# Relational graph attention layer with residual and layer normalization

A Trainium2 kernel in raw Bass, and a series of changes to it. Each change is traced through the code, then its result is given.

The kernel first projects 49 node tiles through 15 weight blocks on the tensor engine, adds the biases on the vector engine and stores K, V and Q tables in DRAM from the sync queue. Two loops of 782 edge tiles follow. The first gathers K and Q rows, forms the scores and keeps a running maximum per segment in `max_tab`; the second forms the exponentials and scatter-adds weighted V rows and denominators into `sum_tab`, with duplicate segments of a tile combined through a matmul with `eq`. A last loop over node tiles divides, sums over the five relations, adds bias and residual, and normalizes. Every engine runs its own stream, all buffers are single copies except `x_sb`, `stage` and the four projection banks, and only counted semaphores order the streams.

## The reference

~~~python
import numpy as np
import jax
import jax.numpy as jnp
def _softmax(x, axis=-1):
    return jax.nn.softmax(x, axis=axis)
def _gelu(x):
    return jax.nn.gelu(x, approximate=True)
def _silu(x):
    return jax.nn.silu(x)
def _sigmoid(x):
    return jax.nn.sigmoid(x)
def _layernorm(x, axis=-1, eps=1e-05):
    m = jnp.mean(x, axis=axis, keepdims=True)
    v = jnp.var(x, axis=axis, keepdims=True)
    return (x - m) / jnp.sqrt(v + eps)
def _scatter_add(tgt, idx, src, axis=0):
    return tgt.at[idx].add(src)
def _segment_sum(src, seg, n):
    return jax.ops.segment_sum(src, seg, n)
kernel_name = 'mk_gnn_resnorm_d1_gnn_r8_258065'
def setup_inputs(seed: int=0):
    np.random.seed(seed)
    _w = jnp.asarray
    def _rec_inputs():
        import jax
        import jax.numpy as jnp
        _gk = jax.random.key(seed)
        x = -0.0003713 + 1 * jax.random.normal(jax.random.fold_in(_gk, 1), (6250, 256), jnp.float32)
        src = jax.random.randint(jax.random.fold_in(_gk, 2), (100000,), 0, 6250, jnp.int32)
        dst = jax.random.randint(jax.random.fold_in(_gk, 3), (100000,), 0, 6250, jnp.int32)
        _o = jnp.argsort(dst, stable=True)
        src = src[_o]
        dst = dst[_o]
        edge_type_5 = jax.random.randint(jax.random.fold_in(_gk, 12), (100000,), 0, 5, jnp.int32)
        return (x, src, dst, edge_type_5)
    x, src, dst, edge_type_5 = _rec_inputs()
    def _L0_gnn_setup():
        import jax, jax.numpy as jnp
        import numpy as np
        N = 6250
        E = 100000
        IN = 256
        HEADS = 4
        OUT = 64
        R = 5
        HD = HEADS * OUT
        key = jax.random.key(seed)
        ks = jax.random.split(key, 10)
        x = jax.random.normal(ks[0], (N, IN), jnp.float32)
        src = jax.random.randint(ks[1], (E,), 0, N, jnp.int32)
        dst = jax.random.randint(ks[2], (E,), 0, N, jnp.int32)
        edge_index = jnp.stack([src, dst])
        edge_type = jax.random.randint(ks[3], (E,), 0, R, jnp.int32)
        wlim = float(np.sqrt(6.0 / (IN + HD)))
        blim = float(1.0 / np.sqrt(IN))
        Wq = jax.random.uniform(ks[4], (R, IN, HD), jnp.float32, -wlim, wlim)
        Wk = jax.random.uniform(ks[5], (R, IN, HD), jnp.float32, -wlim, wlim)
        Wv = jax.random.uniform(ks[6], (R, IN, HD), jnp.float32, -wlim, wlim)
        bq = jax.random.uniform(ks[7], (R, HD), jnp.float32, -blim, blim)
        bk = jax.random.uniform(ks[8], (R, HD), jnp.float32, -blim, blim)
        bv = jax.random.uniform(ks[9], (R, HD), jnp.float32, -blim, blim)
        bias = jnp.zeros((HD,), jnp.float32)
        return {'x': x, 'edge_index': edge_index, 'edge_type': edge_type, 'Wq': Wq, 'bq': bq, 'Wk': Wk, 'bk': bk, 'Wv': Wv, 'bv': bv, 'bias': bias}
    _L0_gnn_all = _L0_gnn_setup()
    _L0_gnn_in = {k: v for k, v in _L0_gnn_all.items() if k in ('Wq', 'bq', 'Wk', 'bk', 'Wv', 'bv', 'bias')}
    del _L0_gnn_all
    return {'x': x, 'src': src, 'dst': dst, 'edge_type_5': edge_type_5, 'L0_gnn_Wq': _L0_gnn_in['Wq'], 'L0_gnn_bq': _L0_gnn_in['bq'], 'L0_gnn_Wk': _L0_gnn_in['Wk'], 'L0_gnn_bk': _L0_gnn_in['bk'], 'L0_gnn_Wv': _L0_gnn_in['Wv'], 'L0_gnn_bv': _L0_gnn_in['bv'], 'L0_gnn_bias': _L0_gnn_in['bias']}
def reference(x, src, dst, edge_type_5, L0_gnn_Wq, L0_gnn_bq, L0_gnn_Wk, L0_gnn_bk, L0_gnn_Wv, L0_gnn_bv, L0_gnn_bias):
    import jax
    import jax.numpy as jnp
    def _L0_gnn_ref(x, edge_index, edge_type, Wq, bq, Wk, bk, Wv, bv, bias):
        import jax, jax.numpy as jnp
        import numpy as np
        N = 6250
        E = 100000
        IN = 256
        HEADS = 4
        OUT = 64
        R = 5
        HD = HEADS * OUT
        scale = OUT ** (-0.5)
        Q = (jnp.einsum('nc,rch->rnh', x, Wq) + bq[:, None, :]).reshape(R, N, HEADS, OUT)
        K = (jnp.einsum('nc,rch->rnh', x, Wk) + bk[:, None, :]).reshape(R, N, HEADS, OUT)
        V = (jnp.einsum('nc,rch->rnh', x, Wv) + bv[:, None, :]).reshape(R, N, HEADS, OUT)
        src, dst = (edge_index[0], edge_index[1])
        q_i = Q[edge_type, dst]
        k_j = K[edge_type, src]
        v_j = V[edge_type, src]
        score = jnp.sum(q_i * k_j, axis=-1) * scale
        seg = dst * R + edge_type
        m = jax.ops.segment_max(score, seg, num_segments=N * R)
        e = jnp.exp(score - m[seg])
        s = jax.ops.segment_sum(e, seg, num_segments=N * R)
        alpha = e / s[seg]
        out = jax.ops.segment_sum(v_j * alpha[..., None], dst, num_segments=N)
        return out.reshape(N, HD) + bias
    edge_index = jnp.stack([src, dst])
    x = _layernorm(x + _L0_gnn_ref(x, edge_index, edge_type_5, L0_gnn_Wq, L0_gnn_bq, L0_gnn_Wk, L0_gnn_bk, L0_gnn_Wv, L0_gnn_bv, L0_gnn_bias), axis=-1)
    return x
_drawn_inputs = setup_inputs
def setup_inputs(seed=0):
    import zlib
    import numpy as np
    out = dict(_drawn_inputs(seed))
    spreads = {'L0_gnn_bias': (0.0, 0.1)}
    factors = {'L0_gnn_bq': 3.653, 'L0_gnn_bk': 8.0}
    for name, (base, spread) in spreads.items():
        noise = np.random.default_rng([zlib.crc32(name.encode()), seed]).standard_normal(out[name].shape)
        drawn = base * np.exp(spread * noise) if base else spread * noise
        out[name] = jnp.asarray(drawn.astype(out[name].dtype))
    for name, factor in factors.items():
        out[name] = (out[name] * factor).astype(out[name].dtype)
    return out
~~~

## The kernel

This version passes the check below.

~~~python
from contextlib import ExitStack
import concourse.bass as bass
from concourse import mybir
P = 128
def gnn_kernel(nc, x, src, dst, etype, Wq, bq, Wk, bk, Wv, bv, bias, out):
    f32, i32 = mybir.dt.float32, mybir.dt.int32
    ALU, ACT, AX = mybir.AluOpType, mybir.ActivationFunctionType, mybir.AxisListType
    N, C = x.shape
    R = Wq.shape[0]
    H, D = 4, C // 4
    E = src.shape[0]
    T = -(-E // P)
    FULL = E // T
    REST = E - FULL * T
    KC = C // P
    SEG = N * R
    TRASH = SEG + 1
    ROWS = -(-(TRASH + P) // (6 * P)) * 6 * P
    FILLS = 6
    W = C + H
    NT = -(-N // P)
    LASTN = N - (NT - 1) * P
    UNITS = 3 * R
    CH = 2 * C
    NCH = -(-UNITS // 2)
    NB = 4
    BIG = 3.0e38
    EPS = 1e-5
    SCALE = float(D) ** -0.5
    k_tab = nc.dram_tensor("k_tab", (SEG, C), f32).ap()
    v_tab = nc.dram_tensor("v_tab", (SEG, C), f32).ap()
    q_tab = nc.dram_tensor("q_tab", (SEG, C), f32).ap()
    max_tab = nc.dram_tensor("max_tab", (ROWS, H), f32).ap()
    sum_tab = nc.dram_tensor("sum_tab", (ROWS, W), f32).ap()
    sum_rows = sum_tab[0:SEG, :].rearrange("(n r) w -> n (r w)", r=R)
    tabs = [t.rearrange("(n r) c -> n (r c)", r=R) for t in (k_tab, v_tab, q_tab)]
    ctx = ExitStack()
    with ctx:
        def sb(name, shape, dt=f32):
            return ctx.enter_context(nc.sbuf_tensor(name, shape, dt))
        def pb(name, shape, dt=f32):
            return ctx.enter_context(nc.psum_tensor(name, shape, dt))
        def sem(name):
            return ctx.enter_context(nc.semaphore(name))
        w_sb = sb("w_sb", [P, KC, UNITS, C])
        b_sb = sb("b_sb", [P, UNITS, C])
        bias_sb = sb("bias_sb", [P, C])
        x_sb = sb("x_sb", [P, 2, C])
        xT_sb = sb("xT_sb", [P, KC, P])
        stage = sb("stage", [P, 2, UNITS * C])
        ident = sb("ident", [P, P])
        before = sb("before", [P, P])
        trash = sb("trash", [P, 1])
        part_i = sb("part_i", [P, 1], i32)
        low = sb("low", [P, ROWS // P * H])
        zero = sb("zero", [P, ROWS // P // FILLS * W])
        src_i = sb("src_i", [P, T], i32)
        dst_i = sb("dst_i", [P, T], i32)
        typ_i = sb("typ_i", [P, T], i32)
        typ_f = sb("typ_f", [P, T])
        tmp_f = sb("tmp_f", [P, T])
        seg_f = sb("seg_f", [P, T])
        ix_all = sb("ix_all", [P, T, 3], i32)
        scat_all = sb("scat_all", [P, T], i32)
        scores = sb("scores", [P, T, H])
        ix = sb("ix", [P, 4], i32)
        key = sb("key", [P, 1])
        kt = sb("kt", [P, C])
        qt = sb("qt", [P, C])
        prod = sb("prod", [P, C])
        eq = sb("eq", [P, P])
        pen = sb("pen", [P, P])
        junk = sb("junk", [P, P])
        dup = sb("dup", [P, 1])
        first = sb("first", [P, 1])
        scat_f = sb("scat_f", [P, 1])
        sc = sb("sc", [P, H])
        masked = sb("masked", [P, H, P])
        m_old = sb("m_old", [P, H])
        m_tile = sb("m_tile", [P, H])
        m_new = sb("m_new", [P, H])
        diff = sb("diff", [P, H])
        pay = sb("pay", [P, W])
        tot = sb("tot", [P, W])
        fin_in = sb("fin_in", [P, R, W])
        fin_x = sb("fin_x", [P, C])
        rden = sb("rden", [P, R, H])
        wnum = sb("wnum", [P, R, C])
        y = sb("y", [P, C])
        stats = sb("stats", [P, 6])
        mv = sb("mv", [P, 2])
        std = sb("std", [P, 1])
        eps_t = sb("eps_t", [P, 1])
        rstd = sb("rstd", [P, 1])
        o_sb = sb("o_sb", [P, C])
        xT_ps = pb("xT_ps", [P, KC * P])
        banks = [pb(f"proj_ps{i}", [P, CH]) for i in range(NB)]
        key_ps = pb("key_ps", [P, P])
        srow_ps = pb("srow_ps", [P, H, P])
        tot_ps = pb("tot_ps", [P, W])
        s_const = sem("s_const")
        s_pool = sem("s_pool")
        s_init = sem("s_init")
        s_w = sem("s_w")
        s_edges = sem("s_edges")
        s_x = [sem("s_x0"), sem("s_x1")]
        s_xT = sem("s_xT")
        s_xTc = sem("s_xTc")
        s_proj = sem("s_proj")
        s_bank = sem("s_bank")
        s_tab = [sem("s_tab0"), sem("s_tab1")]
        s_dve = sem("s_dve")
        s_ix = sem("s_ix")
        s_kt, s_qt, s_mt = sem("s_kt"), sem("s_qt"), sem("s_mt")
        s_key = sem("s_key")
        s_krow = sem("s_krow")
        s_sc = sem("s_sc")
        s_srow = sem("s_srow")
        s_mnew = sem("s_mnew")
        s_mout = sem("s_mout")
        s_chA = sem("s_chA")
        s_ixB = sem("s_ixB")
        s_vB, s_mB = sem("s_vB"), sem("s_mB")
        s_diff = sem("s_diff")
        s_exp = sem("s_exp")
        s_pay = sem("s_pay")
        s_tot = sem("s_tot")
        s_totc = sem("s_totc")
        s_add = sem("s_add")
        s_chB = sem("s_chB")
        s_fin, s_finx, s_var, s_std, s_o, s_out, s_chF = (sem("s_fin"), sem("s_finx"), sem("s_var"), sem("s_std"), sem("s_o"),
                                                  sem("s_out"), sem("s_chF"))
        class Chain:
            def __init__(self, eng, sem, base=0):
                self.eng, self.sem, self.base, self.n = eng, sem, base, 0
            def __call__(self, ins, apart=False):
                self.n += 1
                ins.then_inc(self.sem, 1)
                self.eng.wait_ge(self.sem, self.base + self.n)
                if apart:
                    self.eng.nop(nofuse=True)
        def signal(eng, ins, sem, value):
            ins.then_inc(sem, 1)
            eng.wait_ge(sem, value)
        def wait_apart(eng, sem, value):
            eng.wait_ge(sem, value)
            eng.nop(nofuse=True)
        block = ctx.enter_context(nc.Block())
        LA, LB, LF = 13, 2, 8
        @block.gpsimd
        def _(pool):
            c = Chain(pool, s_pool)
            c(nc.gpsimd.memset(ident[:], 0.0))
            c(nc.gpsimd.affine_select(out=ident[:], in_=ident[:], compare_op=ALU.not_equal, fill=1.0,
                                      base=0, pattern=[[-1, P]], channel_multiplier=1))
            c(nc.gpsimd.memset(before[:], 1.0))
            c(nc.gpsimd.affine_select(out=before[:], in_=before[:], compare_op=ALU.is_gt, fill=0.0,
                                      base=0, pattern=[[-1, P]], channel_multiplier=1))
            c(nc.gpsimd.iota(part_i[:], [[1, 1]], base=TRASH, channel_multiplier=1))
            nc.gpsimd.memset(eps_t[:], EPS).then_inc(s_const, 1)
            pool.wait_ge(s_init, 5)
            pool.dma_start(max_tab.rearrange("(p g) h -> p (g h)", p=P), low[:]).then_inc(s_mout, 16)
            for f in range(FILLS):
                pool.dma_start(sum_tab.rearrange("(p f g) w -> p f (g w)", p=P, f=FILLS)[:, f, :],
                               zero[:]).then_inc(s_add, 16)
            pool.wait_ge(s_tab[0], 48 * (NT // 2 + 1))
            pool.wait_ge(s_tab[1], 48 * (NT // 2))
            with pool.Fori(0, T) as t:
                wait_apart(pool, s_ix, t + 1)
                pool.indirect_dma_start(kt[:], None, k_tab,
                                        bass.IndirectOffsetOnAxis(ap=ix[:, 0:1], axis=0)).then_inc(s_kt, 16)
                pool.indirect_dma_start(qt[:], None, q_tab,
                                        bass.IndirectOffsetOnAxis(ap=ix[:, 1:2], axis=0)).then_inc(s_qt, 16)
                wait_apart(pool, s_mout, 16 * (t + 1))
                pool.indirect_dma_start(m_old[:], None, max_tab,
                                        bass.IndirectOffsetOnAxis(ap=ix[:, 2:3], axis=0)).then_inc(s_mt, 16)
                wait_apart(pool, s_mnew, t + 1)
                pool.indirect_dma_start(max_tab, bass.IndirectOffsetOnAxis(ap=ix[:, 3:4], axis=0),
                                        m_new[:], None).then_inc(s_mout, 16)
            with pool.Fori(0, T) as t:
                wait_apart(pool, s_ixB, t + 1)
                pool.indirect_dma_start(kt[:], None, v_tab,
                                        bass.IndirectOffsetOnAxis(ap=ix[:, 0:1], axis=0)).then_inc(s_vB, 16)
                pool.wait_ge(s_mout, 16 * (T + 1))
                pool.indirect_dma_start(m_old[:], None, max_tab,
                                        bass.IndirectOffsetOnAxis(ap=ix[:, 2:3], axis=0)).then_inc(s_mB, 16)
                wait_apart(pool, s_totc, t + 1)
                wait_apart(pool, s_add, 16 * (t + FILLS))
                pool.indirect_dma_start(sum_tab, bass.IndirectOffsetOnAxis(ap=ix[:, 3:4], axis=0),
                                        tot[:], None, compute_op=ALU.add).then_inc(s_add, 16)
        @block.sync
        def _(sp):
            for j, w in enumerate((Wk, Wv, Wq)):
                for k in range(KC):
                    sp.dma_start(w_sb[:, k, j * R:(j + 1) * R, :],
                                 w[:, k * P:(k + 1) * P, :].rearrange("r p c -> p r c")).then_inc(s_w, 16)
            for j, b in enumerate((bk, bv, bq)):
                sp.dma_start(b_sb[:, j * R:(j + 1) * R, :].rearrange("p r c -> p (r c)"),
                             b.rearrange("(o r) c -> o (r c)", o=1).broadcast_to([P, R * C])).then_inc(s_w, 16)
            sp.dma_start(bias_sb[:], bias.rearrange("(o c) -> o c", o=1).broadcast_to([P, C])).then_inc(s_w, 16)
            sp.wait_ge(s_init, 3)
            for a, v in ((src_i, src), (dst_i, dst), (typ_i, etype)):
                sp.dma_start(a[0:FULL, :], v[0:FULL * T].rearrange("(p t) -> p t", t=T)).then_inc(s_edges, 16)
                sp.dma_start(a[FULL:FULL + 1, 0:REST],
                             v[FULL * T:E].rearrange("(p t) -> p t", p=1)).then_inc(s_edges, 16)
            def load(t, n, slot, wait):
                if wait is not None:
                    sp.wait_ge(s_xT, wait)
                sp.dma_start(x_sb[0:n, slot, :], x[bass.ds(t * P, n), :]).then_inc(s_x[slot], 16)
            def store(t, n, slot):
                sp.wait_ge(s_bank, NB + NCH * (t + 1))
                for j in range(3):
                    sp.dma_start(tabs[j][bass.ds(t * P, n), :],
                                 stage[0:n, slot, j * R * C:(j + 1) * R * C]).then_inc(s_tab[slot], 16)
            load(0, P, 0, None)
            load(1, P, 1, None)
            with sp.Fori(0, NT // 2 - 1) as i:
                for u in range(2):
                    store(2 * i + u, P, u)
                    load(2 * i + u + 2, P, u, 2 * i + u + 1)
            store(NT - 3, P, 0)
            load(NT - 1, LASTN, 0, NT - 2)
            store(NT - 2, P, 1)
            store(NT - 1, LASTN, 0)
            sp.wait_ge(s_add, 16 * (T + FILLS))
            def finish(t, n):
                sp.wait_ge(s_o, t + 1)
                sp.dma_start(fin_in[0:n, :, :].rearrange("p r w -> p (r w)"),
                             sum_rows[bass.ds(t * P, n), :]).then_inc(s_fin, 16)
                sp.dma_start(fin_x[0:n, :], x[bass.ds(t * P, n), :]).then_inc(s_finx, 16)
                sp.wait_ge(s_o, t + 2)
                sp.dma_start(out[bass.ds(t * P, n), :], o_sb[0:n, :]).then_inc(s_out, 16)
                wait_apart(sp, s_out, 16 * (t + 1))
            with sp.Fori(0, NT - 1) as t:
                finish(t, P)
            finish(NT - 1, LASTN)
        @block.tensor
        def _(pe):
            pe.wait_ge(s_const, 1)
            pe.wait_ge(s_w, 16 * (3 * KC + 4))
            def project(t, n, slot, loads):
                pe.wait_ge(s_x[slot], loads)
                pe.wait_ge(s_xTc, t + 1)
                for k in range(KC):
                    last = nc.tensor.transpose(xT_ps[:, k * P:k * P + n], x_sb[0:n, slot, k * P:(k + 1) * P],
                                               ident[0:n, 0:n])
                last.then_inc(s_xT, 1)
                pe.wait_ge(s_xTc, t + 2)
                for c in range(NCH):
                    w = min(CH, UNITS * C - c * CH)
                    pe.wait_ge(s_bank, NCH * t + c + 1)
                    for k in range(KC):
                        last = nc.tensor.matmul(banks[c % NB][0:n, 0:w], xT_sb[:, k, 0:n],
                                                w_sb[:, k, :, :].rearrange("p u c -> p (u c)")[:, c * CH:c * CH + w],
                                                start=(k == 0), stop=(k == KC - 1))
                    last.then_inc(s_proj, 1)
            with pe.Fori(0, NT // 2) as i:
                for u in range(2):
                    project(2 * i + u, P, u, 16 * (i + 1))
            project(NT - 1, LASTN, 0, 16 * (NT // 2 + 1))
            with pe.Fori(0, T) as t:
                pe.wait_ge(s_key, t + 1)
                nc.tensor.transpose(key_ps[:], key[:, 0:1].broadcast_to([P, P]), ident[:]).then_inc(s_krow, 1)
                pe.wait_ge(s_sc, t + 1)
                for h in range(H):
                    last = nc.tensor.transpose(srow_ps[:, h, :], sc[:, h:h + 1].broadcast_to([P, P]), ident[:])
                last.then_inc(s_srow, 1)
            with pe.Fori(0, T) as t:
                pe.wait_ge(s_key, T + t + 1)
                nc.tensor.transpose(key_ps[:], key[:, 0:1].broadcast_to([P, P]), ident[:]).then_inc(s_krow, 1)
                pe.wait_ge(s_pay, t + 1)
                nc.tensor.matmul(tot_ps[:], eq[:], pay[:], start=True, stop=True).then_inc(s_tot, 1)
        @block.scalar
        def _(act):
            act.wait_ge(s_init, 5)
            def copy_xT(t, n):
                act.wait_ge(s_xT, t + 1)
                act.wait_ge(s_proj, NCH * t + NCH)
                nc.scalar.copy(xT_sb[:, :, 0:n], xT_ps[:, :].rearrange("p (k n) -> p k n", n=P)[:, :, 0:n]
                               ).then_inc(s_xTc, 1)
            with act.Fori(0, NT - 1) as t:
                copy_xT(t, P)
            copy_xT(NT - 1, LASTN)
            with act.Fori(0, T) as t:
                act.wait_ge(s_diff, t + 1)
                nc.scalar.activation(pay[:, C:W], diff[:], ACT.Exp).then_inc(s_exp, 1)
            with act.Fori(0, NT) as t:
                act.wait_ge(s_var, t + 1)
                nc.scalar.activation(std[:], mv[:, 1:2], ACT.Sqrt, bias=eps_t[:]).then_inc(s_std, 1)
        @block.vector
        def _(dve):
            nc.vector.memset(src_i[:], 0).then_inc(s_init, 1)
            nc.vector.memset(dst_i[:], N).then_inc(s_init, 1)
            nc.vector.memset(typ_i[:], 0).then_inc(s_init, 1)
            nc.vector.memset(low[:], -BIG).then_inc(s_init, 1)
            nc.vector.memset(zero[:], 0.0).then_inc(s_init, 1)
            nc.vector.memset(stage[:, 0, 0:1], 0.0).then_inc(s_bank, NB)
            nc.vector.memset(xT_sb[:, 0, 0:1], 0.0).then_inc(s_xTc, 1)
            nc.vector.memset(stage[:, 0, 1:2], 0.0).then_inc(s_proj, NCH)
            nc.vector.memset(mv[:], 0.0).then_inc(s_o, 1)
            nc.vector.memset(fin_in[:], 0.0)
            dve.wait_ge(s_const, 1)
            dve.wait_ge(s_w, 16 * (3 * KC + 4))
            def stage_tile(t, n, slot, stored):
                if stored is not None:
                    dve.wait_ge(s_tab[slot], stored)
                for c in range(NCH):
                    w = min(CH, UNITS * C - c * CH)
                    dve.wait_ge(s_proj, NCH * t + NCH + c + 1)
                    last = nc.vector.tensor_tensor(stage[0:n, slot, c * CH:c * CH + w], banks[c % NB][0:n, 0:w],
                                                   b_sb[0:n, :, :].rearrange("p u c -> p (u c)")[:, c * CH:c * CH + w],
                                                   ALU.add)
                    last.then_inc(s_bank, 1)
            stage_tile(0, P, 0, None)
            stage_tile(1, P, 1, None)
            with dve.Fori(1, NT // 2) as i:
                for u in range(2):
                    stage_tile(2 * i + u, P, u, 48 * i)
            stage_tile(NT - 1, LASTN, 0, 48 * (NT // 2))
            dve.wait_ge(s_edges, 16 * 6)
            c = Chain(dve, s_dve)
            c(nc.vector.tensor_copy(typ_f[:], typ_i[:]))
            c(nc.vector.tensor_copy(tmp_f[:], src_i[:]))
            c(nc.vector.scalar_tensor_tensor(out=tmp_f[:], in0=tmp_f[:], scalar=float(R), in1=typ_f[:],
                                             op0=ALU.mult, op1=ALU.add))
            c(nc.vector.tensor_copy(ix_all[:, :, 0], tmp_f[:]))
            c(nc.vector.tensor_copy(tmp_f[:], dst_i[:]))
            c(nc.vector.scalar_tensor_tensor(out=seg_f[:], in0=tmp_f[:], scalar=float(R), in1=typ_f[:],
                                             op0=ALU.mult, op1=ALU.add))
            c(nc.vector.tensor_scalar(tmp_f[:], seg_f[:], float(SEG - 1), None, ALU.min))
            c(nc.vector.tensor_copy(ix_all[:, :, 1], tmp_f[:]))
            c(nc.vector.tensor_copy(ix_all[:, :, 2], seg_f[:]))
            c(nc.vector.tensor_copy(trash[:], part_i[:]))
            def equal(c, t, turn):
                signal(dve, nc.vector.tensor_copy(key[:], seg_f[:, bass.ds(t, 1)]), s_key, turn + t + 1)
                dve.wait_ge(s_krow, turn + t + 1)
                c(nc.vector.tensor_scalar(eq[:], key_ps[:], key[:, 0:1], None, ALU.is_equal))
            with dve.Fori(0, T) as t:
                c = Chain(dve, s_chA, t * LA)
                signal(dve, nc.vector.tensor_copy(ix[:, 0:3], ix_all[:, bass.ds(t, 1), :].rearrange("p o c -> p (o c)")), s_ix, t + 1)
                equal(c, t, 0)
                c(nc.vector.tensor_tensor(junk[:], eq[:], before[:], ALU.mult))
                c(nc.vector.tensor_reduce(dup[:], junk[:], AX.X, ALU.max))
                c(nc.vector.tensor_tensor(first[:], trash[:], key[:], ALU.subtract))
                c(nc.vector.scalar_tensor_tensor(out=scat_f[:], in0=first[:], scalar=dup[:, 0:1], in1=key[:],
                                                 op0=ALU.mult, op1=ALU.add))
                c(nc.vector.tensor_copy(ix[:, 3:4], scat_f[:]))
                c(nc.vector.tensor_copy(scat_all[:, bass.ds(t, 1)], scat_f[:]))
                dve.wait_ge(s_kt, 16 * (t + 1))
                dve.wait_ge(s_qt, 16 * (t + 1))
                c(nc.vector.tensor_tensor(prod[:], kt[:], qt[:], ALU.mult))
                c(nc.vector.tensor_reduce(sc[:], prod[:].rearrange("p (h d) -> p h d", h=H), AX.X, ALU.add))
                c(nc.vector.tensor_scalar(sc[:], sc[:], SCALE, None, ALU.mult))
                signal(dve, nc.vector.tensor_copy(scores[:, bass.ds(t, 1), :].rearrange("p o h -> p (o h)"), sc[:]), s_sc, t + 1)
                c(nc.vector.tensor_scalar(pen[:], eq[:], 1.0, BIG, ALU.subtract, ALU.mult))
                dve.wait_ge(s_srow, t + 1)
                c(nc.vector.tensor_tensor(masked[:], srow_ps[:], pen[:, None, :].broadcast_to([P, H, P]), ALU.add))
                c(nc.vector.tensor_reduce(m_tile[:], masked[:], AX.X, ALU.max))
                dve.wait_ge(s_mt, 16 * (t + 1))
                signal(dve, nc.vector.tensor_tensor(m_new[:], m_tile[:], m_old[:], ALU.max), s_mnew, t + 1)
                dve.wait_ge(s_mout, 16 * (t + 2))
                assert c.n == LA, c.n
            with dve.Fori(0, T) as t:
                c = Chain(dve, s_chB, t * LB)
                c(nc.vector.tensor_copy(ix[:, 0:3], ix_all[:, bass.ds(t, 1), :].rearrange("p o c -> p (o c)")))
                signal(dve, nc.vector.tensor_copy(ix[:, 3:4], scat_all[:, bass.ds(t, 1)]), s_ixB, t + 1)
                equal(c, t, T)
                dve.wait_ge(s_mB, 16 * (t + 1))
                signal(dve, nc.vector.tensor_tensor(diff[:], scores[:, bass.ds(t, 1), :].rearrange("p o h -> p (o h)"),
                                          m_old[:], ALU.subtract), s_diff, t + 1)
                dve.wait_ge(s_exp, t + 1)
                dve.wait_ge(s_vB, 16 * (t + 1))
                signal(dve, nc.vector.tensor_tensor(pay[:, 0:C].rearrange("p (h d) -> p h d", h=H),
                                          kt[:].rearrange("p (h d) -> p h d", h=H),
                                          pay[:, C:W].unsqueeze(2).broadcast_to([P, H, D]), ALU.mult), s_pay, t + 1)
                dve.wait_ge(s_tot, t + 1)
                signal(dve, nc.vector.tensor_copy(tot[:], tot_ps[:]), s_totc, t + 1)
                dve.wait_ge(s_add, 16 * (t + FILLS + 1))
                assert c.n == LB, c.n
            def finish(t, n):
                c = Chain(dve, s_chF, t * LF)
                dve.wait_ge(s_fin, 16 * (t + 1))
                dve.wait_ge(s_finx, 16 * (t + 1))
                c(nc.vector.tensor_scalar(rden[0:n], fin_in[0:n, :, C:W], 1e-30, None, ALU.max))
                c(nc.vector.reciprocal(rden[0:n], rden[0:n]))
                for r in range(R):
                    last = nc.vector.tensor_tensor(wnum[0:n, r, :].rearrange("p (h d) -> p h d", h=H),
                                                   fin_in[0:n, r, 0:C].rearrange("p (h d) -> p h d", h=H),
                                                   rden[0:n, r, :].unsqueeze(2).broadcast_to([n, H, D]), ALU.mult)
                c(last)
                c(nc.vector.tensor_reduce(y[0:n, :], wnum[0:n].rearrange("p r c -> p c r"), AX.X, ALU.add))
                c(nc.vector.tensor_tensor(y[0:n, :], y[0:n, :], bias_sb[0:n, :], ALU.add))
                c(nc.vector.tensor_tensor(y[0:n, :], y[0:n, :], fin_x[0:n, :], ALU.add))
                c(nc.vector.bn_stats(stats[0:n, :], y[0:n, :]), apart=True)
                signal(dve, nc.vector.bn_aggr(mv[0:n, :], stats[0:n, :]), s_var, t + 1)
                dve.wait_ge(s_std, t + 1)
                c(nc.vector.reciprocal(rstd[0:n], std[0:n]))
                signal(dve, nc.vector.tensor_scalar(o_sb[0:n, :], y[0:n, :], mv[0:n, 0:1], rstd[0:n, 0:1],
                                          ALU.subtract, ALU.mult), s_o, t + 2)
                assert c.n == LF, c.n
            with dve.Fori(0, NT - 1) as t:
                finish(t, P)
            finish(NT - 1, LASTN)
_INS = ["x", "src", "dst", "edge_type_5", "L0_gnn_Wq", "L0_gnn_bq", "L0_gnn_Wk", "L0_gnn_bk", "L0_gnn_Wv",
        "L0_gnn_bv", "L0_gnn_bias"]
def kernel(**inputs):
    import numpy as np
    import concourse.bacc as bacc
    from concourse.bass_utils import run_bass_kernel_spmd as run
    nc = bacc.Bacc("TRN2", target_bir_lowering=False, num_devices=1)
    arrays = {f"in_{n}": np.ascontiguousarray(inputs[n]) for n in _INS}
    args = [nc.dram_tensor(n, a.shape, mybir.dt.from_np(a.dtype), kind="ExternalInput").ap()
            for n, a in arrays.items()]
    out = nc.dram_tensor("out_0", inputs["x"].shape, mybir.dt.float32, kind="ExternalOutput").ap()
    gnn_kernel(nc, *args, out)
    return run(nc, [arrays], core_ids=[0]).results[0]["out_0"]
~~~

## The check

Each version is built for the chip and then run in the instruction-level simulator with its race detector on. The run must end, and the outputs must be finite and agree with the reference within bounds. A version can fail by a data race (a PSUM bank conflict among them), a semaphore race, a deadlock, NaN or inf, wrong values, a read of memory that it has not written, or a refusal by the build. The simulator fills memory that was never written with NaN and refuses most reads of bytes that still belong to an earlier tile.

## Change 1, to the kernel above

~~~diff
--- before.py
+++ after.py
@@ -230,10 +230,11 @@
                 sp.dma_start(fin_x[0:n, :], x[bass.ds(t * P, n), :]).then_inc(s_finx, 16)
                 sp.wait_ge(s_o, t + 2)
                 sp.dma_start(out[bass.ds(t * P, n), :], o_sb[0:n, :]).then_inc(s_out, 16)
-                wait_apart(sp, s_out, 16 * (t + 1))
+                sp.wait_ge(s_out, 16 * (t + 1))
             with sp.Fori(0, NT - 1) as t:
                 finish(t, P)
             finish(NT - 1, LASTN)
+            sp.wait_ge(s_out, 16 * NT)
         @block.tensor
         def _(pe):
             pe.wait_ge(s_const, 1)
@@ -403,14 +404,16 @@
             finish(NT - 1, LASTN)
 _INS = ["x", "src", "dst", "edge_type_5", "L0_gnn_Wq", "L0_gnn_bq", "L0_gnn_Wk", "L0_gnn_bk", "L0_gnn_Wv",
         "L0_gnn_bv", "L0_gnn_bias"]
+def build(shapes):
+    import concourse.bacc as bacc
+    nc = bacc.Bacc("TRN2", target_bir_lowering=False, num_devices=1)
+    args = [nc.dram_tensor(f"in_{n}", s, mybir.dt.from_np(d), kind="ExternalInput").ap() for n, s, d in shapes]
+    out = nc.dram_tensor("out_0", shapes[0][1], mybir.dt.float32, kind="ExternalOutput").ap()
+    gnn_kernel(nc, *args, out)
+    return nc
 def kernel(**inputs):
     import numpy as np
-    import concourse.bacc as bacc
     from concourse.bass_utils import run_bass_kernel_spmd as run
-    nc = bacc.Bacc("TRN2", target_bir_lowering=False, num_devices=1)
     arrays = {f"in_{n}": np.ascontiguousarray(inputs[n]) for n in _INS}
-    args = [nc.dram_tensor(n, a.shape, mybir.dt.from_np(a.dtype), kind="ExternalInput").ap()
-            for n, a in arrays.items()]
-    out = nc.dram_tensor("out_0", inputs["x"].shape, mybir.dt.float32, kind="ExternalOutput").ap()
-    gnn_kernel(nc, *args, out)
+    nc = build([(n, arrays[f"in_{n}"].shape, arrays[f"in_{n}"].dtype) for n in _INS])
     return run(nc, [arrays], core_ids=[0]).results[0]["out_0"]
~~~

The change replaces `wait_apart` on `s_out` at the end of the sync `finish` with a plain `sp.wait_ge`, adds a wait for `16 * NT` after the last tile, and moves kernel construction into `build`. Two things are to be checked: whether each store from `o_sb` lands before the vector engine rewrites `o_sb`, and whether the tensors that `build` declares match `arrays` in name, shape and order.

The sync `finish` stores `o_sb` with `.then_inc(s_out, 16)` and then stands at `sp.wait_ge(s_out, 16 * (t + 1))`. With one store per tile, that count exists only when the stores of tiles 0 to t have all landed. The loads of `fin_in` and `fin_x` for tile t + 1 come behind this wait in the sync stream, and the vector `finish` of tile t + 1 begins by waiting for those loads on `s_fin` and `s_finx`. The new write of `o_sb` therefore follows the load, the load follows the wait, and the wait follows the store. The dropped `nop` carried no count. The added line asks for 16 * 49 = 784, which the last `finish` has already reached.

`build` receives its triples in the order of `_INS` and names each tensor `f"in_{n}"`, the key used in `arrays`. Shapes and dtypes are read from those same arrays. The order x, src, dst, edge type, weights, bias is the parameter order of `gnn_kernel`, and `shapes[0][1]` is the shape of `x`, as `out_0` needs.

Verdict: it passes the check.

Result: the version passed the check.

## Change 2, on top of change 1

~~~diff
--- before.py
+++ after.py
@@ -230,7 +230,6 @@
                 sp.dma_start(fin_x[0:n, :], x[bass.ds(t * P, n), :]).then_inc(s_finx, 16)
                 sp.wait_ge(s_o, t + 2)
                 sp.dma_start(out[bass.ds(t * P, n), :], o_sb[0:n, :]).then_inc(s_out, 16)
-                sp.wait_ge(s_out, 16 * (t + 1))
             with sp.Fori(0, NT - 1) as t:
                 finish(t, P)
             finish(NT - 1, LASTN)
~~~

The change removes the wait on `s_out` from the sync `finish`, leaving the single wait for `16 * NT` after the last tile. Two things are to be checked: whether the final wait on `s_out` covers every store to `out`, and whether each store has finished reading `o_sb` before the vector engine writes the next tile into it.

There are 49 stores of 16 increments each, so `s_out` ends at 784, and `sp.wait_ge(s_out, 16 * NT)` asks for 784. Every store to `out` is covered before the sync stream ends.

The vector stream never waits on `s_out`; before it writes `o_sb` it waits on `s_fin` and `s_finx`. Sync now issues the next tile's loads directly behind the store. The Trainium skill, page "DMA: Bandwidth & Descriptors", says that a semaphore increment lands after every earlier write of the same DMA engine, and that a sync-issued DMA uses the largest k up to 16 dividing its slowest dimension. A store or load of 128 rows uses 16 engines, so a full load's count implies that the store before it landed.

The last tile has LASTN = 106 rows, and 106 = 2 * 53 gives k = 2. Its loads report for two engines only, while the preceding 128-row store runs on sixteen. `s_fin` and `s_finx` can be complete with that store still reading `o_sb` on the other fourteen. The vector engine's last write of `o_sb` is unordered against it.

Verdict: it fails with a data race.

Result: the version failed with a data race.

~~~text
RaceCondition: Single-core race (core 0)
WRITE(o_sb) without proper synchronization with prior op READ(o_sb) that updates s_out to 768, but this WRITE only waited on s_out >= 752. The prior op is SDMA packets on HWDGE queue of SP (qSPDynamicHW) engines 0,1,2,3,4,5,6,7,8,9,10,11,12,13,14,15 (#355 on engine 0).
Prior Instruction I-251 :  SP DMACopy wait:S[s_o]>=R[SP_tmp_248] out=[dt.float32@out_0_set:R[SP_tmp_245][[256, 128], [1, 256]], R64[SP_bcreg1_lo:SP_bcreg1_hi]] in=[dt.float32@o_sb_set:[[256, 128], [1, 256]], R64[SP_bcreg1_lo:SP_bcreg1_hi]] queue=qSPDynamicHW mode=Copy oob_is_err=True cce_op=AluOpType.bypass single_packet=False ant_dge_precooked=True  update:S[s_out]+=16
[cut]
~~~

## Change 3, on top of change 1

~~~diff
--- before.py
+++ after.py
@@ -222,7 +222,7 @@
             load(NT - 1, LASTN, 0, NT - 2)
             store(NT - 2, P, 1)
             store(NT - 1, LASTN, 0)
-            sp.wait_ge(s_add, 16 * (T + FILLS))
+            sp.wait_ge(s_add, 16 * (T + 1))
             def finish(t, n):
                 sp.wait_ge(s_o, t + 1)
                 sp.dma_start(fin_in[0:n, :, :].rearrange("p r w -> p (r w)"),
@@ -234,7 +234,6 @@
             with sp.Fori(0, NT - 1) as t:
                 finish(t, P)
             finish(NT - 1, LASTN)
-            sp.wait_ge(s_out, 16 * NT)
         @block.tensor
         def _(pe):
             pe.wait_ge(s_const, 1)
~~~

The change lowers the sync engine's wait on `s_add` before `finish` from `16 * (T + FILLS)` to `16 * (T + 1)` and removes the last wait for `16 * NT` on `s_out`. Two things are to be checked: whether every scatter-add into `sum_tab` has landed before `fin_in` is loaded from `sum_rows`, and whether the last store to `out` is awaited inside `finish`.

`s_add` receives 16 from each of six fills and from each of T = 782 scatter-adds, 16 * 788 = 12608 in all. Sync now waits for 16 * 783 = 12528, which is 80 short, or five DMAs. Gpsimd issues the adds one at a time, each behind the full count of those before it, so the wait opens once the adds of iterations 0 to 776 have landed. Those of iterations 777 to 781 are still to come.

Sync then meets `sp.wait_ge(s_o, t + 1)` with t = 0, which the vector engine's `memset` of `mv` satisfied long before. It issues the load of `fin_in` from `sum_rows`, a view of `sum_tab`. The gpsimd loop waits on nothing that sync signals after this load, so the next scatter-add writes `sum_tab` unordered against the load that reads it. Sums can be taken without the last edges' terms.

The other place holds: `finish` still ends with a wait for 16 * (t + 1) on `s_out`, 784 for the last tile, which covers all 49 stores.

Verdict: it fails with a data race.

Result: the version failed with a data race.

~~~text
RaceCondition: Single-core race (core 0)
WRITE(sum_tab) without proper synchronization with prior op READ(sum_tab) that updates s_fin to 16, but this WRITE only waited on s_fin >= 0. Both are SDMA packets (numbered per (queue, engine) ring, over the whole run, in the order their producers registered them): prior is packets on HWDGE queue of SP (qSPDynamicHW) engines 0,1,2,3,4,5,6,7,8,9,10,11,12,13,14,15 (#212 on engine 0); current is packet #5468 on SWDGE queue 0 (qPoolDynamic) engine 0: different DMA queues, and nothing but a waited semaphore orders packets across queues. Remedy: wait the earlier DMA's semaphore before issuing the l [cut]
[cut]
~~~

## Change 4, to the kernel above

~~~diff
--- before.py
+++ after.py
@@ -185,7 +185,7 @@
                 pool.indirect_dma_start(m_old[:], None, max_tab,
                                         bass.IndirectOffsetOnAxis(ap=ix[:, 2:3], axis=0)).then_inc(s_mB, 16)
                 wait_apart(pool, s_totc, t + 1)
-                wait_apart(pool, s_add, 16 * (t + FILLS))
+                wait_apart(pool, s_add, 16 * (t + 1))
                 pool.indirect_dma_start(sum_tab, bass.IndirectOffsetOnAxis(ap=ix[:, 3:4], axis=0),
                                         tot[:], None, compute_op=ALU.add).then_inc(s_add, 16)
         @block.sync
~~~

The change lowers the value of `s_add` for which the gpsimd queue waits before each scatter-add from `16 * (t + FILLS)` to `16 * (t + 1)`. Two things are to be checked: whether all fills of `sum_tab` have landed before the first scatter-add touches it, and whether each later scatter-add is ordered after the one before it through the vector engine's wait on `s_add`.

At t = 0 the gpsimd wait now asks for 16 on `s_add`, while the six fills add 96. Another line covers the fills: `pool.wait_ge(s_mout, 16 * (T + 1))` stands in front of the add and asks for all 783 writes of `max_tab`. The 782 scatters among them were issued by gpsimd after the fills. The Trainium skill, page "DMA: Bandwidth & Descriptors", states that for a DMA issued from gpsimd all 16 engines post their increment, and that an increment lands only after every earlier write of its engine. The full `s_mout` count therefore means that the fills have landed on all 16 engines.

For the later adds, the vector engine ends iteration t with `dve.wait_ge(s_add, 16 * (t + FILLS + 1))`, the count of six fills and adds 0 to t. Only then does it raise `s_ixB` and `s_totc` to t + 2. Gpsimd waits for both values before it issues add t + 1. Each add thus starts after the previous one has landed, whatever its own `s_add` wait asks for.

Verdict: it passes the check.

Result: the version passed the check.
